# A change to a kernel

A Trainium2 kernel in raw Bass. Each change is traced through the code before it is run; then its result is given, and at the end why.

## The inputs

From the reference program:

~~~python
kernel_name = 'mk_xattn_ffn_d2_seqx_r4_d2b562'
~~~

The reference program's inputs, by name, type and shape:

~~~text
x: float32 [16, 128, 256]
ctx_1024: float32 [16, 128, 256]
L0_xattn_Wq: float32 [256, 256]
L0_xattn_Wk: float32 [256, 256]
L0_xattn_Wv: float32 [256, 256]
L0_xattn_Wo: float32 [256, 256]
L0_ffn_ln1_g: float32 [256]
L0_ffn_ln1_b: float32 [256]
L0_ffn_w1: float32 [1024, 256]
L0_ffn_b1: float32 [1024]
L0_ffn_ln2_g: float32 [1024]
L0_ffn_ln2_b: float32 [1024]
L0_ffn_w2: float32 [256, 1024]
L0_ffn_b2: float32 [256]
L1_xattn_ifgate_w: float32 [16, 768]
L1_xattn_ifgate_b: float32 [16]
L1_xattn_outnorm_w: float32 [256]
L1_ffn_weight: float32 [256, 256]
L1_ffn_gate_w: float32 [8, 256]
L1_ffn_lora_U: float32 [8, 16, 256]
L1_ffn_lora_V: float32 [8, 256, 16]
~~~

## The kernel

This version passes the check below. Parts that the changes do not touch are left out, as marked.

~~~python
from contextlib import ExitStack
import concourse.bass as bass
from concourse import mybir
F32 = mybir.dt.float32
BF16 = mybir.dt.bfloat16
ALU = mybir.AluOpType
ACT = mybir.ActivationFunctionType
AX_X = mybir.AxisListType.X
NB, S, D = 16, 128, 256
KC = D // 128
H0, DH0 = 16, 16
H1, DH1 = 8, 32
F = 1024
FC = F // 128
E, R = 8, 16
ER = E * R
NM = D + ER + E
EPS = 1e-5
MAGIC = 12582912.0
PARTS = 3
STACK = 6 * DH0
LOADED = 7 * 16
STORED = 2 * 16
GP = 2
NG = NB // GP
class Turn:
    def __init__(self, b, slot, used):
        self.b, self.slot, self.used = b, slot, used
def peeled(t, n, unroll, stages):
    return [Turn(b, b % unroll, b // unroll) if 0 <= b < n else None for b in range(t, t - stages, -1)]
def pipeline(eng, n, unroll, stages, turn, head=4, first=0, tail=True):
    for t in range(first, n + stages - 1 if tail else n):
        turn(*peeled(t, n, unroll, stages))
def done(eng, sem, at, count, per=1, extra=0):
    if isinstance(at.b, int) and per * (at.b + count) + extra <= 0:
        return
    eng.wait_ge(sem, (at.b + count) * per + extra)
class Chain:
    def __init__(self, eng, sem, per):
        self.eng, self.sem, self.per = eng, sem, per
    def start(self, at):
        self.base, self.n = at.b * self.per, 0
# ... lines 43 to 46 left out
    def link(self, ins):
        self.eng.wait_ge(self.sem, self.mark(ins))
    def end(self):
        assert self.n == self.per, (self.n, self.per)
def build(nc, A):
    ctx = ExitStack()
    with ctx:
        def sb(name, shape, dt=F32):
            return ctx.enter_context(nc.sbuf_tensor(name, shape, dt))
        def sem(name):
            return ctx.enter_context(nc.semaphore(name))
        scr_q = nc.dram_tensor("scr_q", [NG, PARTS, GP, 128, KC * S], BF16, kind="Internal").ap()
        scr_k = nc.dram_tensor("scr_k", [NG, PARTS, GP, 128, KC * S], BF16, kind="Internal").ap()
        X = sb("X", [128, NB, D])
        CTXT = sb("CTXT", [128, KC, NB * S])
        QT = sb("QT", [128, KC, NB * S])
# ... lines 63 to 67 left out
        wg = sb("wg", [128, 2 * KC + KC, 2 * H1])
# ... lines 69 to 72 left out
        gbias = rows[:, 4 * D + 3 * F:]
        identf = sb("identf", [128, 128]); identb = sb("identb", [128, 128], BF16)
        upper = sb("upper", [128, 128]); maskb = sb("maskb", [128, 128], BF16)
        onesf = sb("onesf", [128, 128]); mhalf = sb("mhalf", [128, H1])
        sel = sb("sel", [128, PARTS, NB, 4, H1], BF16)
# ... lines 78 to 80 left out
        spare = sb("spare", [128, 2])
# ... lines 82 to 99 left out
        PS = ctx.enter_context(nc.psum_tensor("PS", [128, 8, 512], F32))
# ... lines 101 to 128 left out
        h2T = sb("h2T", [128, FC, S], BF16)
# ... lines 130 to 137 left out
        sm3 = [sb(f"sm3_{i}", [128, 4]) for i in range(2)]
# ... lines 139 to 143 left out
        n3 = sb("n3", [128, D])
        PRET = w1f[:].rearrange("p c n -> p (c n)")[0:2 * H1, :]
# ... lines 146 to 154 left out
        b_m2 = sem("b_down_done"); b_n3 = sem("b_n3_ready"); b_t3 = sem("b_n3_transposed")
        b_QT = sem("b_QT_ready"); b_pre = sem("b_gates_projected"); b_PRE = sem("b_gates_ready")
        b_x = sem("b_x_updated")
        Ig = sb("Ig", [128, NB, H1]); spg = sb("spg", [128, NB, H1])
        eg = sb("eg", [128, NB, H1]); ug = sb("ug", [128, NB, H1])
        dg = sb("dg", [128, NB, H1]); th = sb("th", [128, NB, 2 * H1])
        preg = sb("preg", [128, NB, 2 * H1])
        aT = sb("aT", [128, S]); nMT = sb("nMT", [128, S]); MT = sb("MT", [128, S])
        resg = sb("resg", [128, 2, S])
        part = [sb(f"gpart{i}", [128, PARTS, S], BF16) for i in range(2)]
        APARTS = sb("APARTS", [128, 4, S], BF16); MPARTS = sb("MPARTS", [128, 4, S], BF16)
        Mt = sb("Mt", [128, 128]); EM = sb("EM", [128, NB, H1])
        g = sem("g_vector_chain"); g_tp = sem("g_gates_transposed"); g_pre = sem("g_pre_ready")
        g_th = sem("g_tanh_ready"); g_act = sem("g_scalar_steps"); g_pe = sem("g_sums_ready")
        g_e = sem("g_u_less_one_ready"); g_sel = sem("g_parts_placed"); g_AP = sem("g_a_parts_ready")
        g_a = sem("g_a_parts_chain"); g_m = sem("g_max_parts_chain")
        vx2 = [sb(f"vx2{i}", [128, H1, 64]) for i in range(2)]
        dT = [lnT[i][:].rearrange("p c t -> p (c t)") for i in range(2)]
        smT = [lnb[i][:].rearrange("p c t -> p (c t)") for i in range(2)]
# ... lines 174 to 251 left out
            def turn_a(f, _b, _c):
                if f and not (isinstance(f.b, int) and f.b < 4):
                    if not isinstance(f.b, int) and f.slot == 0:
                        for i in range(2):
                            sp.wait_ge(p_stored[i], NG // 2 * STORED)
                    load_stacks(f)
                if f and isinstance(f.b, int) and 2 <= f.b < 6:
                    load_weights(f.b - 2)
# ... lines 260 to 268 left out
            def turn_cd(n, _a, _b, _c, _e, d):
                if n:
                    load_c(n)
                if d:
                    store_out(d)
# ... lines 274 to 324 left out
            def turn_a(_f, _b, _c, d):
                if d:
                    z = sm1[d.slot % 2]
                    pool.wait_ge(l_w, d.b + 1)
                    gp.tensor_tensor(z[:, 3:4], z[:, 2:3], mhalf[:, 0:1], ALU.pow).then_inc(l_r, 1)
                    pool.wait_ge(l_c, d.b * 7 + 4)
                    gp.tensor_tensor(X[:, d.b, :], X[:, d.b, :], b2r, ALU.add).then_inc(l_xb, 1)
                    if 9 <= d.b < 12:
                        scale_rows(d.b - 9)
# ... lines 334 to 360 left out
            def turn_cd(_n, _a, b, c, _e, _d):
                if b:
                    pool.wait_ge(c_y, b.b + 1)
                    done(pool, c_x, b, -1)
                    gp.tensor_tensor(hv[b.slot % 2], yc[b.slot % 2][:, :, 0:DH1],
                                     gain.rearrange("p (h e) -> p h e", h=H1), ALU.mult).then_inc(c_yg, 1)
                if c:
                    z = smd[c.slot % 2]
                    pool.wait_ge(d_w, c.b + 1)
                    done(pool, d_n, c, -1)
                    gp.tensor_tensor(z[:, 3:4], z[:, 2:3], mhalf[:, 0:1], ALU.pow).then_inc(d_p, 1)
                    pool.wait_ge(d_p, c.b + 1)
                    gp.tensor_tensor(z[:, 5:6], z[:, 4:5], z[:, 3:4], ALU.mult).then_inc(d_r, 1)
                if b:
                    pool.wait_ge(c_ms, b.b + 1)
                    gp.tensor_tensor(rr[b.slot % 2][:], ms[b.slot % 2][:], mhalf[:], ALU.pow).then_inc(c_rr, 1)
            pipeline(pool, NB, 4, 6, turn_cd)
        @block.vector
        def _(dve):
# ... lines 380 to 541 left out
                done(dve, b_gl, b, -1)
                v.scalar_tensor_tensor(out=hb[b.slot], in0=PS[:, 2:4, :].rearrange("p a n -> p (a n)"),
                                       scalar=unit1[:, b.b:b.b + 1], in1=b1r, op0=ALU.mult, op1=ALU.add).then_inc(b_hb, 1)
            q2 = Chain(dve, b_c2, 2)
            q3 = Chain(dve, b_c3, 2)
            q4 = Chain(dve, b_c4, 2)
            def stats2(b, tau):
# ... lines 549 to 569 left out
            def turn_b(tau, _a, b, _p, _q, c, d, _e, _f, _g):
# ... lines 571 to 580 left out
                    q3.end()
                if b:
                    hidden(b)
                if d:
                    q4.start(d)
                    zd = sm4[d.slot % 2]
                    dve.wait_ge(b_m2, d.b + 1)
                    dve.wait_ge(l_xb, d.b + 1)
                    v.scalar_tensor_tensor(out=X[:, d.b, :], in0=PS[:, 0, 0:256], scalar=sm3[d.slot % 2][:, 1:2], in1=X[:, d.b, :],
                                           op0=ALU.mult, op1=ALU.add).then_inc(b_x, 1)
                    dve.wait_ge(b_x, d.b + 1)
                    take_wait(1)
# ... lines 593 to 598 left out
                    stats2(b, tau)
                if b or d:
                    spreads(b, d, tau)
            pipeline(dve, NB, 4, 4, turn_a, tail=False)
            turn_a(*peeled(NB, NB, 4, 4))
            first, last, before_last = Turn(0, 0, 0), Turn(NB - 1, 3, 3), Turn(NB - 2, 2, 3)
            normalise(last)
# ... lines 606 to 612 left out
            centred = ln1_centre(last, ln1_stats(last))
            turn_b(2, *peeled(2, NB, 4, 9))
            ln1_scale(last, centred)
            for tau in range(3, NB + 8):
                turn_b(tau, *peeled(tau, NB, 4, 9))
            gn = [0]
            def link(ins):
                gn[0] += 1
                ins.then_inc(g, 1)
                dve.wait_ge(g, gn[0])
            dve.wait_ge(g_tp, 1)
            v.tensor_tensor(preg[:], PS[:, 0, 0:256].rearrange("p (b n) -> p b n", b=NB),
                            gbias.unsqueeze(1).to_broadcast([128, NB, 2 * H1]), ALU.add).then_inc(g_pre, 1)
            dve.wait_ge(g_th, 1)
            v.tensor_scalar(Ig[:], th[:, :, 0:H1], 15.0, None, ALU.mult)
            invu = preg[:, :, 0:H1]
            dve.wait_ge(g_act, 1)
            link(v.tensor_scalar(ug[:], eg[:], 1.0, None, ALU.add))
            v.tensor_scalar(dg[:], ug[:], -1.0, None, ALU.add).then_inc(g_e, 1)
            link(v.reciprocal(invu, ug[:]))
            dve.wait_ge(g_e, 1)
            link(v.tensor_tensor(dg[:], eg[:], dg[:], ALU.subtract))
            link(v.tensor_tensor(dg[:], dg[:], invu, ALU.mult))
            dve.wait_ge(g_act, 2)
            v.tensor_tensor(spg[:], spg[:], dg[:], ALU.add).then_inc(g_pre, 1)
            dve.wait_ge(g_pe, 1)
            (pa, ra), (pm, rm) = [(part[n], resg[:, n, :]) for n in range(2)]
            link(v.tensor_copy(aT[:], PS[:, 1, 0:128]))
            v.tensor_copy(pa[:, 0, :], aT[:]).then_inc(g_a, 1)
            link(v.tensor_tensor_scan(MT[:], aT[:], aT[:], -3.0e38, ALU.max, ALU.max))
            v.tensor_scalar(nMT[:], MT[:], -1.0, None, ALU.mult).then_inc(g_m, 1)
            dve.wait_ge(g_a, 1)
            v.tensor_tensor(ra, aT[:], pa[:, 0, :], ALU.subtract).then_inc(g_a, 1)
            dve.wait_ge(g_m, 1)
            v.tensor_copy(pm[:, 0, :], nMT[:]).then_inc(g_m, 1)
            dve.wait_ge(g_a, 2)
            v.tensor_copy(pa[:, 1, :], ra).then_inc(g_a, 1)
            dve.wait_ge(g_m, 2)
            v.tensor_tensor(rm, nMT[:], pm[:, 0, :], ALU.subtract).then_inc(g_m, 1)
            dve.wait_ge(g_a, 3)
            v.tensor_tensor(pa[:, 2, :], ra, pa[:, 1, :], ALU.subtract).then_inc(g_a, 1)
            dve.wait_ge(g_m, 3)
            v.tensor_copy(pm[:, 1, :], rm).then_inc(g_m, 1)
            dve.wait_ge(g_m, 4)
            v.tensor_tensor(pm[:, 2, :], rm, pm[:, 1, :], ALU.subtract).then_inc(g_m, 1)
            dve.wait_ge(g_tp, 2)
            link(v.tensor_copy(Mt[:], PS[:, 1, 128:256]))
            v.tensor_tensor(Mt[:], Mt[:], PS[:, 1, 256:384], ALU.subtract).then_inc(g_pre, 1)
            dve.wait_ge(g_sel, 2)
            v.tensor_copy(MPARTS[:], PS[:, 5, :].rearrange("p (g s) -> p g s", g=4)).then_inc(g_pre, 1)
            SC1 = float(DH1) ** -0.5
            k1 = Chain(dve, d_c1, 2)
            k2 = Chain(dve, d_c2, 1)
            cc = Chain(dve, c_ch, 5)
            def turn_cd(_n, a, b, c, _e, d):
                def weights(n):
                    if n == 0:
                        dve.wait_ge(c_s, a.b + 1)
                        done(dve, c_pv, a, 0)
                    dve.wait_ge(c_d, a.b * 2 + n + 1)
                    v.scalar_tensor_tensor(out=smT[n].rearrange("p (j t) -> p j t", j=4),
                                           in0=PS[:, 2:6, n * 128:(n + 1) * 128], scalar=SC1,
                                           in1=dT[n].rearrange("p (j t) -> p j t", j=4),
                                           op0=ALU.mult, op1=ALU.mult).then_inc(c_sm, 1)
# ... lines 677 to 689 left out
                if a:
                    weights(0)
                    weights(1)
                if c:
                    dve.wait_ge(c_yg, c.b + 1)
                    dve.wait_ge(c_rr, c.b + 1)
                    v.tensor_tensor(hv[c.slot % 2], hv[c.slot % 2],
# ... lines 697 to 699 left out
                    if d.b >= 2:
                        dve.wait_ge(d_st[d.slot % 2], d.b // 2 * 16)
                    v.tensor_tensor(outb[d.slot % 2], PS[:, 7, 0:D], X[:, d.b, :], ALU.add).then_inc(d_o, 1)
                if c:
                    dve.wait_ge(c_hd, c.b + 1)
                    v.tensor_tensor(X[:, c.b, :], hd[c.slot % 2][:], X[:, c.b, :], ALU.add).then_inc(c_x, 1)
                if b:
                    cc.start(b)
                    yb_l = yc[b.slot % 2][:, :, DH1]
                    dve.wait_ge(c_y, b.b + 1)
                    b_neg = cc.mark(v.scalar_tensor_tensor(out=den[:, :, 0], in0=yb_l, scalar=-1.0, in1=EM[:, b.b, :],
                                                           op0=ALU.mult, op1=ALU.max))
                if c:
                    k1.start(c)
# ... lines 714 to 742 left out
                    v.scalar_tensor_tensor(out=ms[b.slot % 2][:], in0=den[:, :, 0], scalar=1.0 / DH1, in1=den[:, :, 3],
                                           op0=ALU.mult, op1=ALU.add).then_inc(c_ms, 1)
                    cc.end()
            pipeline(dve, NB, 4, 6, turn_cd)
        @block.scalar
        def _(act):
            s = nc.scalar
# ... lines 750 to 778 left out
            def columns(a):
                act.wait_ge(b_t1, a.b + 1)
                done(act, b_m1, a, 0)
                s.activation(hT[:].rearrange("p c t -> p (c t)"), PS[:, 4, 0:256], ACT.Copy, bias=-MAGIC).then_inc(b_hT, 1)
# ... lines 783 to 786 left out
                def exp(hg):
                    act.wait_ge(a_s2, b.b * 4 + hg + 1)
                    done(act, a_pv, b, -1, 4, hg + 1)
                    s.activation(pT[:, hg, :], PS[:, hg % 2, :], ACT.Exp, scale=float(DH0) ** -0.5).then_inc(a_e, 1)
# ... lines 791 to 815 left out
            def gelu(b):
                act.wait_ge(b_hb, b.b + 1)
                done(act, b_n2, b, -1)
                s.activation(gl[b.slot], hb[b.slot], ACT.Gelu, scale=wmean[:, 0:1]).then_inc(b_gl, 1)
            def turn_b(tau, a, b, p, _q, c, d, e, f, g):
                if d:
                    act.wait_ge(b_t8, d.b + 1)
                    done(act, b_m2, d, 0)
# ... lines 824 to 826 left out
                    columns(a)
                if g:
                    act.wait_ge(b_pre, g.b + 1)
                    s.activation(PRET[:, g.b * S:(g.b + 1) * S], PS[0:2 * H1, 1, 0:S], ACT.Copy).then_inc(b_PRE, 1)
                if c:
                    if c.b == 0:
                        act.wait_ge(s_tern, 2)
                    act.wait_ge(b_s3, c.b + 1)
                    done(act, b_t8, c, 0)
                    s.activation(u2, n2[c.slot], ACT.Copy, scale=sm3[c.slot % 2][:, 3:4], bias=MAGIC).then_inc(b_u2, 1)
                if f:
                    act.wait_ge(b_t3, f.b + 1)
                    s.activation(QT[:, :, f.b * S:(f.b + 1) * S], PS[:, 7, 0:256].rearrange("p (c t) -> p c t", c=KC),
                                 ACT.Copy).then_inc(b_QT, 1)
# ... lines 841 to 844 left out
                    done(act, b_u2, p, -1)
                    s.activation(n2[p.slot], gl[p.slot], ACT.Identity, scale=rs23[tau % 2][:, 0:1],
                                 bias=sh23[tau % 2][:, 0:1]).then_inc(b_n2, 1)
                if e:
                    act.wait_ge(b_sh, tau - 1)
                    done(act, b_t3, e, 0)
                    s.activation(n3[:], X[:, e.b, :], ACT.Identity, scale=rs23[tau % 2][:, 1:2],
                                 bias=sh23[tau % 2][:, 1:2]).then_inc(b_n3, 1)
            turn_a(*peeled(NB, NB, 4, 5))
            columns(Turn(1, 1, 0))
            gelu(Turn(0, 0, 0))
            turn_a(*peeled(NB + 1, NB, 4, 5))
            turn_b(2, *peeled(2, NB, 4, 9))
            turn_a(*peeled(NB + 2, NB, 4, 5))
            turn_b(3, *peeled(3, NB, 4, 9))
            turn_a(*peeled(NB + 3, NB, 4, 5))
            for tau in range(4, NB + 8):
                turn_b(tau, *peeled(tau, NB, 4, 9))
            act.wait_ge(g_pre, 1)
            s.activation(th[:], preg[:], ACT.Tanh, scale=1.0 / 15.0).then_inc(g_th, 1)
            act.wait_ge(g_th, 1)
            s.activation(eg[:], th[:, :, H1:2 * H1], ACT.Exp, scale=-15.0).then_inc(g_act, 1)
            act.wait_ge(g, 1)
            s.activation(spg[:], ug[:], ACT.Ln).then_inc(g_act, 1)
            act.wait_ge(g_sel, 1)
            s.activation(APARTS[:], PS[:, 4, :].rearrange("p (g s) -> p g s", g=4), ACT.Copy).then_inc(g_AP, 1)
            act.wait_ge(g_pre, 3)
            s.activation(EM[:].rearrange("p b h -> p (b h)"), Mt[:], ACT.Exp, scale=-1.0).then_inc(g_act, 1)
            def turn_cd(n, a, b, c, e, d):
                def exp(half):
                    act.wait_ge(c_arg, n.b * 2 + half + 1)
                    done(act, c_sm, n, -1, 2, half + 1)
                    s.activation(dT[half], PS[:, half, :], ACT.Exp).then_inc(c_d, 1)
# ... lines 878 to 901 left out
                    act.wait_ge(c_pv, a.b + 1)
                    done(act, c_t4, a, 0)
                    s.activation(yTc[:], PS[:, 6, :], ACT.Copy).then_inc(c_yT, 1)
                if n:
                    exp(1)
                if c:
                    act.wait_ge(d_r, c.b + 1)
                    done(act, d_t, c, 0)
                    s.activation(nd[:], X[:, c.b, :], ACT.Identity, scale=smd[c.slot % 2][:, 3:4],
                                 bias=smd[c.slot % 2][:, 5:6]).then_inc(d_n, 1)
            pipeline(act, NB, 4, 6, turn_cd)
        @block.tensor
        def _(pe):
            t = nc.tensor
# ... lines 916 to 943 left out
            def columns(a):
                if a.b == 0:
                    pe.wait_ge(a_v, NB)
                pe.wait_ge(l_u, a.b + 1)
                done(pe, b_hT, a, 0)
                for i in range(KC):
                    last = t.transpose(PS[:, 4, i * 128:(i + 1) * 128], u1[a.b][:, i * 128:(i + 1) * 128], identf[:])
                last.then_inc(b_t1, 1)
# ... lines 952 to 1042 left out
                                        start=(kc == 0), stop=(kc == KC - 1))
                    last.then_inc(a_o, 1)
            pipeline(pe, NB, 4, 3, turn_a, head=8, tail=False)
            def turn_b(a, _b, _p, _q, c, d, _e, f, _g):
                if a:
                    columns(a)
                if f:
                    if f.b == 0:
                        pe.wait_ge(a_x, NB)
                    pe.wait_ge(b_n3, f.b + 1)
                    done(pe, b_QT, f, 0)
                    for i in range(KC):
                        last = t.transpose(PS[:, 7, i * 128:(i + 1) * 128], n3[:, i * 128:(i + 1) * 128], identf[:])
                    last.then_inc(b_t3, 1)
                if d:
                    if d.b == 0:
                        pe.wait_ge(s_tern, 2)
                        pe.wait_ge(a_e, 4 * NB)
                    pe.wait_ge(b_h2T, d.b + 1)
                    done(pe, b_x, d, 0)
                    for i in range(FC):
                        last = t.matmul(PS[:, 0, 0:256], h2T[:, i, :], w2q[:, i, :], start=(i == 0), stop=(i == FC - 1))
                    last.then_inc(b_m2, 1)
                if c:
                    if c.b == 0:
                        pe.wait_ge(a_yT, NB)
                        pe.wait_ge(a_y, NB)
# ... lines 1070 to 1075 left out
                if f:
                    if f.b == 0:
                        pe.wait_ge(s_wq, 6)
                    pe.wait_ge(b_QT, f.b + 1)
                    done(pe, b_PRE, f, 0)
                    for i in range(2 * KC):
                        src = QT if i < KC else CTXT
                        last = t.matmul(PS[0:2 * H1, 1, 0:S], wg[:, i, :], src[:, i % KC, f.b * S:(f.b + 1) * S],
                                        start=(i == 0), stop=(i == 2 * KC - 1))
                    last.then_inc(b_pre, 1)
                if a:
                    up(a)
            turn_a(*peeled(NB, NB, 4, 3))
            columns(Turn(1, 1, 0))
            turn_a(*peeled(NB + 1, NB, 4, 3))
            for tau in range(2, NB + 8):
                turn_b(*peeled(tau, NB, 4, 9))
            pe.wait_ge(b_PRE, NB)
            for b in range(NB):
                last = t.transpose(PS[:, 0, b * 16:(b + 1) * 16], PRET[:, b * S:(b + 1) * S], identf[0:16, 0:16])
            last.then_inc(g_tp, 1)
            If = Ig[:].rearrange("p b h -> p (b h)"); spf = spg[:].rearrange("p b h -> p (b h)")
            pe.wait_ge(g_pre, 2)
            t.matmul(PS[:, 1, 0:128], If, identf[:], start=True, stop=False)
            t.matmul(PS[:, 1, 0:128], spf, upper[:], start=False, stop=True)
            t.matmul(PS[:, 1, 256:384], upper[:], spf, start=True, stop=True).then_inc(g_pe, 1)
            pe.wait_ge(g, 6)
            t.transpose(PS[:, 1, 128:256], MT[:], identf[:]).then_inc(g_tp, 1)
            for n, parts_ready, steps in ((0, g_a, 4), (1, g_m, 5)):
                pe.wait_ge(parts_ready, steps)
                for q in range(4):
                    for k in range(PARTS):
                        last = t.matmul(PS[:, 4 + n, q * 128:(q + 1) * 128],
                                        sel[:, k, 4 * q:4 * q + 4].rearrange("p b s h -> p (b s h)"), part[n][:, k, :],
                                        start=(k == 0), stop=(k == PARTS - 1))
                last.then_inc(g_sel, 1)
            def turn_cd(n, a, b, _c, e, d):
                def log_d(half):
                    if n.b == 0 and half == 0:
                        pe.wait_ge(g_AP, 1)
                        pe.wait_ge(g_pre, 4)
                    done(pe, c_d, n, -1, 2, half + 1)
                    if half == 0:
                        done(pe, c_y, n, -1)
# ... lines 1120 to 1136 left out
                    last.then_inc(c_t4, 1)
                if a:
                    done(pe, c_sm, a, 0, 2)
                    for c in range(KC):
                        for j in range(4):
                            rows32 = slice(32 * j, 32 * j + 32)
                            last = t.matmul(PS[:, 2 + j, c * 128:(c + 1) * 128], CTXT[rows32, c, a.b * S:(a.b + 1) * S],
# ... lines 1144 to 1154 left out
                    t.transpose(PS[:, 6, 0:128], gt[:], identf[:]).then_inc(d_gt, 1)
                if n:
                    log_d(0)
                if d:
                    pe.wait_ge(d_gT, d.b + 1)
                    t.matmul(PS[:, 7, 0:D], gtT[:], wlv[:], start=False, stop=True, skip_group_check=True).then_inc(d_l, 1)
                if a:
# ... lines 1162 to 1165 left out
                                        vx2[a.slot % 2][:, h, :], smT[h // 4][:, (h % 4) * 128:(h % 4 + 1) * 128],
                                        start=True, stop=True)
                    last.then_inc(c_pv, 1)
                if n:
                    log_d(1)
                if e:
                    pe.wait_ge(d_xT, e.b + 1)
                    done(pe, d_o, e, 0)
                    for kc in range(KC):
                        last = t.matmul(PS[:, 7, 0:NM], xT[:, kc, :], wd[:, kc, :], start=(kc == 0), stop=(kc == KC - 1))
                    last.then_inc(d_m, 1)
            pipeline(pe, NB, 4, 6, turn_cd)
def kernel(**inputs):
    import numpy as np
    import concourse.bacc as bacc
# ... lines 1181 to 1201 left out
    aps = {k: nc.dram_tensor("in_" + k, v.shape, mybir.dt.from_np(v.dtype), kind="ExternalInput").ap() for k, v in arrays.items()}
    aps["out"] = nc.dram_tensor("out", [NB, S, D], F32, kind="ExternalOutput").ap()
# ... lines 1204 to 1206 left out
~~~

## The check

Each version is built for the chip and then run in the instruction-level simulator with its race detector on. The run must end, and the outputs must be finite and agree with the reference within bounds. A version can fail by a data race, a semaphore race, a deadlock, NaN or inf, wrong values, a read of memory that it has not written, or a refusal by the build. The simulator fills memory that was never written with NaN and refuses most reads of bytes that still belong to an earlier tile.

## Change 1, to the kernel above

~~~diff
--- before.py
+++ after.py
@@ -155,19 +155,23 @@
         b_m2 = sem("b_down_done"); b_n3 = sem("b_n3_ready"); b_t3 = sem("b_n3_transposed")
         b_QT = sem("b_QT_ready"); b_pre = sem("b_gates_projected"); b_PRE = sem("b_gates_ready")
         b_x = sem("b_x_updated")
-        Ig = sb("Ig", [128, NB, H1]); spg = sb("spg", [128, NB, H1])
-        eg = sb("eg", [128, NB, H1]); ug = sb("ug", [128, NB, H1])
-        dg = sb("dg", [128, NB, H1]); th = sb("th", [128, NB, 2 * H1])
-        preg = sb("preg", [128, NB, 2 * H1])
-        aT = sb("aT", [128, S]); nMT = sb("nMT", [128, S]); MT = sb("MT", [128, S])
-        resg = sb("resg", [128, 2, S])
-        part = [sb(f"gpart{i}", [128, PARTS, S], BF16) for i in range(2)]
-        APARTS = sb("APARTS", [128, 4, S], BF16); MPARTS = sb("MPARTS", [128, 4, S], BF16)
-        Mt = sb("Mt", [128, 128]); EM = sb("EM", [128, NB, H1])
+        HB = NB // 2
+        Ig = sb("Ig", [128, HB, H1]); spg = sb("spg", [128, HB, H1])
+        eg = sb("eg", [128, HB, H1]); ug = sb("ug", [128, HB, H1]); invu = sb("invu", [128, HB, H1])
+        dg = sb("dg", [128, HB, H1]); th = sb("th", [128, HB, 2 * H1])
+        preg = sb("preg", [128, HB, 2 * H1]); e2 = sb("e2", [128, HB, 2 * H1])
+        aT = sb("aT", [64, S]); nMT = sb("nMT", [64, S]); MT = sb("MT", [64, S])
+        resg = sb("resg", [64, 2, S]); Fs = sb("Fs", [128, HB * H1])
+        part = [sb(f"gpart{i}", [64, PARTS, S], BF16) for i in range(2)]
+        AM = sb("AM", [128, 2, 4, S], BF16)
+        APARTS, MPARTS = AM[:, 0], AM[:, 1]
+        warm = sb("warm", [128, 1]); Mt = sb("Mt", [128, HB * H1]); EM = sb("EM", [128, NB, H1])
         g = sem("g_vector_chain"); g_tp = sem("g_gates_transposed"); g_pre = sem("g_pre_ready")
-        g_th = sem("g_tanh_ready"); g_act = sem("g_scalar_steps"); g_pe = sem("g_sums_ready")
-        g_e = sem("g_u_less_one_ready"); g_sel = sem("g_parts_placed"); g_AP = sem("g_a_parts_ready")
-        g_a = sem("g_a_parts_chain"); g_m = sem("g_max_parts_chain")
+        g_e2 = sem("g_exp_of_pre_ready"); g_th = sem("g_tanh_ready"); g_eg = sem("g_exp_ready"); g_ug = sem("g_u_ready")
+        g_dg = sem("g_u_less_one_ready"); g_ln = sem("g_log_ready"); g_sp = sem("g_softplus_ready")
+        g_sum = sem("g_sums_ready"); g_F = sem("g_sums_copied"); g_MT = sem("g_max_ready"); g_mt = sem("g_max_transposed")
+        g_sel = sem("g_parts_placed"); g_A = sem("g_placed_parts_copied"); g_d = sem("g_floor_argument_ready")
+        g_EM = sem("g_floor_ready"); g_a = sem("g_a_parts_chain"); g_m = sem("g_max_parts_chain")
         vx2 = [sb(f"vx2{i}", [128, H1, 64]) for i in range(2)]
         dT = [lnT[i][:].rearrange("p c t -> p (c t)") for i in range(2)]
         smT = [lnb[i][:].rearrange("p c t -> p (c t)") for i in range(2)]
@@ -542,6 +546,67 @@
                 done(dve, b_gl, b, -1)
                 v.scalar_tensor_tensor(out=hb[b.slot], in0=PS[:, 2:4, :].rearrange("p a n -> p (a n)"),
                                        scalar=unit1[:, b.b:b.b + 1], in1=b1r, op0=ALU.mult, op1=ALU.add).then_inc(b_hb, 1)
+            gn = [0]
+            def link(ins):
+                gn[0] += 1
+                ins.then_inc(g, 1)
+                dve.wait_ge(g, gn[0])
+            def biased(x, bank):
+                dve.wait_ge(g_tp, x + 1)
+                v.tensor_tensor(preg[:], PS[:, bank, 0:128].rearrange("p (b n) -> p b n", b=HB),
+                                gbias.unsqueeze(1).to_broadcast([128, HB, 2 * H1]), ALU.add).then_inc(g_pre, 1)
+            def capped(x):
+                dve.wait_ge(g_e2, x + 1)
+                link(v.tensor_scalar(e2[:], e2[:], 1e30, 1.0, ALU.min, ALU.add))
+                link(v.reciprocal(e2[:], e2[:]))
+                v.tensor_scalar(th[:], e2[:], -2.0, 1.0, ALU.mult, ALU.add).then_inc(g_th, 1)
+                dve.wait_ge(g_th, x + 1)
+                v.tensor_scalar(Ig[:], th[:, :, 0:H1], 15.0, None, ALU.mult)
+            def softplus(x):
+                dve.wait_ge(g_eg, x + 1)
+                v.tensor_scalar(ug[:], eg[:], 1.0, None, ALU.add).then_inc(g_ug, 1)
+                dve.wait_ge(g_ug, x + 1)
+                v.tensor_scalar(dg[:], ug[:], -1.0, None, ALU.add).then_inc(g_dg, 1)
+                link(v.reciprocal(invu[:], ug[:]))
+                dve.wait_ge(g_dg, x + 1)
+                link(v.tensor_tensor(dg[:], eg[:], dg[:], ALU.subtract))
+                link(v.tensor_tensor(dg[:], dg[:], invu[:], ALU.mult))
+            def softplus_end(x):
+                dve.wait_ge(g_ln, x + 1)
+                v.tensor_tensor(spg[:], spg[:], dg[:], ALU.add).then_inc(g_sp, 1)
+            def sums_copied(x, bank):
+                dve.wait_ge(g_sum, x + 1)
+                v.tensor_copy(Fs[:], PS[:, bank, 256:320])
+                v.tensor_copy(aT[:], PS[0:64, bank, 0:128]).then_inc(g_F, 1)
+                dve.wait_ge(g_F, x + 1)
+            def gate_parts(x):
+                (pa, ra), (pm, rm) = [(part[n], resg[:, n, :]) for n in range(2)]
+                a0, m0 = 4 * x, 5 * x
+                v.tensor_copy(pa[:, 0, :], aT[:]).then_inc(g_a, 1)
+                v.tensor_tensor_scan(MT[:], aT[:], aT[:], -3.0e38, ALU.max, ALU.max).then_inc(g_MT, 1)
+                dve.wait_ge(g_MT, x + 1)
+                v.tensor_scalar(nMT[:], MT[:], -1.0, None, ALU.mult).then_inc(g_m, 1)
+                dve.wait_ge(g_a, a0 + 1)
+                v.tensor_tensor(ra, aT[:], pa[:, 0, :], ALU.subtract).then_inc(g_a, 1)
+                dve.wait_ge(g_m, m0 + 1)
+                v.tensor_copy(pm[:, 0, :], nMT[:]).then_inc(g_m, 1)
+                dve.wait_ge(g_a, a0 + 2)
+                v.tensor_copy(pa[:, 1, :], ra).then_inc(g_a, 1)
+                dve.wait_ge(g_m, m0 + 2)
+                v.tensor_tensor(rm, nMT[:], pm[:, 0, :], ALU.subtract).then_inc(g_m, 1)
+                dve.wait_ge(g_a, a0 + 3)
+                v.tensor_tensor(pa[:, 2, :], ra, pa[:, 1, :], ALU.subtract).then_inc(g_a, 1)
+                dve.wait_ge(g_m, m0 + 3)
+                v.tensor_copy(pm[:, 1, :], rm).then_inc(g_m, 1)
+                dve.wait_ge(g_m, m0 + 4)
+                v.tensor_tensor(pm[:, 2, :], rm, pm[:, 1, :], ALU.subtract).then_inc(g_m, 1)
+            def placed(x, bank):
+                dve.wait_ge(g_sel, x + 1)
+                v.tensor_copy(AM[:, :, 2 * x:2 * x + 2, :],
+                              PS[:, bank, :].rearrange("p (n q s) -> p n q s", n=2, q=2)).then_inc(g_A, 1)
+            def floor_argument(x, bank):
+                dve.wait_ge(g_mt, x + 1)
+                v.tensor_tensor(Mt[:], PS[:, bank, 0:64], Fs[:], ALU.subtract).then_inc(g_d, 1)
             q2 = Chain(dve, b_c2, 2)
             q3 = Chain(dve, b_c3, 2)
             q4 = Chain(dve, b_c4, 2)
@@ -581,12 +646,21 @@
                     q3.end()
                 if b:
                     hidden(b)
+                if tau == NB:
+                    biased(0, 4)
+                elif tau == NB + 1:
+                    capped(0)
+                elif tau == NB + 2:
+                    softplus_end(0)
+                elif tau == NB + 3:
+                    placed(0, 2)
+                    floor_argument(0, 3)
                 if d:
                     q4.start(d)
                     zd = sm4[d.slot % 2]
                     dve.wait_ge(b_m2, d.b + 1)
                     dve.wait_ge(l_xb, d.b + 1)
-                    v.scalar_tensor_tensor(out=X[:, d.b, :], in0=PS[:, 0, 0:256], scalar=sm3[d.slot % 2][:, 1:2], in1=X[:, d.b, :],
+                    v.scalar_tensor_tensor(out=X[:, d.b, :], in0=PS[:, 0 if d.b < NB - 3 else 4, 0:256], scalar=sm3[d.slot % 2][:, 1:2], in1=X[:, d.b, :],
                                            op0=ALU.mult, op1=ALU.add).then_inc(b_x, 1)
                     dve.wait_ge(b_x, d.b + 1)
                     take_wait(1)
@@ -599,6 +673,11 @@
                     stats2(b, tau)
                 if b or d:
                     spreads(b, d, tau)
+                if tau == NB + 1:
+                    softplus(0)
+                elif tau == NB + 2:
+                    sums_copied(0, 3)
+                    gate_parts(0)
             pipeline(dve, NB, 4, 4, turn_a, tail=False)
             turn_a(*peeled(NB, NB, 4, 4))
             first, last, before_last = Turn(0, 0, 0), Turn(NB - 1, 3, 3), Turn(NB - 2, 2, 3)
@@ -613,58 +692,13 @@
             centred = ln1_centre(last, ln1_stats(last))
             turn_b(2, *peeled(2, NB, 4, 9))
             ln1_scale(last, centred)
-            for tau in range(3, NB + 8):
+            for tau in range(3, NB + 5):
                 turn_b(tau, *peeled(tau, NB, 4, 9))
-            gn = [0]
-            def link(ins):
-                gn[0] += 1
-                ins.then_inc(g, 1)
-                dve.wait_ge(g, gn[0])
-            dve.wait_ge(g_tp, 1)
-            v.tensor_tensor(preg[:], PS[:, 0, 0:256].rearrange("p (b n) -> p b n", b=NB),
-                            gbias.unsqueeze(1).to_broadcast([128, NB, 2 * H1]), ALU.add).then_inc(g_pre, 1)
-            dve.wait_ge(g_th, 1)
-            v.tensor_scalar(Ig[:], th[:, :, 0:H1], 15.0, None, ALU.mult)
-            invu = preg[:, :, 0:H1]
-            dve.wait_ge(g_act, 1)
-            link(v.tensor_scalar(ug[:], eg[:], 1.0, None, ALU.add))
-            v.tensor_scalar(dg[:], ug[:], -1.0, None, ALU.add).then_inc(g_e, 1)
-            link(v.reciprocal(invu, ug[:]))
-            dve.wait_ge(g_e, 1)
-            link(v.tensor_tensor(dg[:], eg[:], dg[:], ALU.subtract))
-            link(v.tensor_tensor(dg[:], dg[:], invu, ALU.mult))
-            dve.wait_ge(g_act, 2)
-            v.tensor_tensor(spg[:], spg[:], dg[:], ALU.add).then_inc(g_pre, 1)
-            dve.wait_ge(g_pe, 1)
-            (pa, ra), (pm, rm) = [(part[n], resg[:, n, :]) for n in range(2)]
-            link(v.tensor_copy(aT[:], PS[:, 1, 0:128]))
-            v.tensor_copy(pa[:, 0, :], aT[:]).then_inc(g_a, 1)
-            link(v.tensor_tensor_scan(MT[:], aT[:], aT[:], -3.0e38, ALU.max, ALU.max))
-            v.tensor_scalar(nMT[:], MT[:], -1.0, None, ALU.mult).then_inc(g_m, 1)
-            dve.wait_ge(g_a, 1)
-            v.tensor_tensor(ra, aT[:], pa[:, 0, :], ALU.subtract).then_inc(g_a, 1)
-            dve.wait_ge(g_m, 1)
-            v.tensor_copy(pm[:, 0, :], nMT[:]).then_inc(g_m, 1)
-            dve.wait_ge(g_a, 2)
-            v.tensor_copy(pa[:, 1, :], ra).then_inc(g_a, 1)
-            dve.wait_ge(g_m, 2)
-            v.tensor_tensor(rm, nMT[:], pm[:, 0, :], ALU.subtract).then_inc(g_m, 1)
-            dve.wait_ge(g_a, 3)
-            v.tensor_tensor(pa[:, 2, :], ra, pa[:, 1, :], ALU.subtract).then_inc(g_a, 1)
-            dve.wait_ge(g_m, 3)
-            v.tensor_copy(pm[:, 1, :], rm).then_inc(g_m, 1)
-            dve.wait_ge(g_m, 4)
-            v.tensor_tensor(pm[:, 2, :], rm, pm[:, 1, :], ALU.subtract).then_inc(g_m, 1)
-            dve.wait_ge(g_tp, 2)
-            link(v.tensor_copy(Mt[:], PS[:, 1, 128:256]))
-            v.tensor_tensor(Mt[:], Mt[:], PS[:, 1, 256:384], ALU.subtract).then_inc(g_pre, 1)
-            dve.wait_ge(g_sel, 2)
-            v.tensor_copy(MPARTS[:], PS[:, 5, :].rearrange("p (g s) -> p g s", g=4)).then_inc(g_pre, 1)
             SC1 = float(DH1) ** -0.5
             k1 = Chain(dve, d_c1, 2)
             k2 = Chain(dve, d_c2, 1)
             cc = Chain(dve, c_ch, 5)
-            def turn_cd(_n, a, b, c, _e, d):
+            def turn_cd(t, _n, a, b, c, _e, d):
                 def weights(n):
                     if n == 0:
                         dve.wait_ge(c_s, a.b + 1)
@@ -690,6 +724,16 @@
                 if a:
                     weights(0)
                     weights(1)
+                if t == 4:
+                    biased(1, 1)
+                elif t == 5:
+                    capped(1)
+                elif t == 6:
+                    softplus_end(1)
+                elif t == 7:
+                    placed(1, 1)
+                elif t == 8:
+                    floor_argument(1, 1)
                 if c:
                     dve.wait_ge(c_yg, c.b + 1)
                     dve.wait_ge(c_rr, c.b + 1)
@@ -700,6 +744,8 @@
                     if d.b >= 2:
                         dve.wait_ge(d_st[d.slot % 2], d.b // 2 * 16)
                     v.tensor_tensor(outb[d.slot % 2], PS[:, 7, 0:D], X[:, d.b, :], ALU.add).then_inc(d_o, 1)
+                if t == 6:
+                    sums_copied(1, 1)
                 if c:
                     dve.wait_ge(c_hd, c.b + 1)
                     v.tensor_tensor(X[:, c.b, :], hd[c.slot % 2][:], X[:, c.b, :], ALU.add).then_inc(c_x, 1)
@@ -707,6 +753,8 @@
                     cc.start(b)
                     yb_l = yc[b.slot % 2][:, :, DH1]
                     dve.wait_ge(c_y, b.b + 1)
+                    if b.b % HB == 0:
+                        dve.wait_ge(g_EM, b.b // HB + 1)
                     b_neg = cc.mark(v.scalar_tensor_tensor(out=den[:, :, 0], in0=yb_l, scalar=-1.0, in1=EM[:, b.b, :],
                                                            op0=ALU.mult, op1=ALU.max))
                 if c:
@@ -743,7 +791,12 @@
                     v.scalar_tensor_tensor(out=ms[b.slot % 2][:], in0=den[:, :, 0], scalar=1.0 / DH1, in1=den[:, :, 3],
                                            op0=ALU.mult, op1=ALU.add).then_inc(c_ms, 1)
                     cc.end()
-            pipeline(dve, NB, 4, 6, turn_cd)
+                if t == 5:
+                    softplus(1)
+                elif t == 6:
+                    gate_parts(1)
+            for t in range(1, NB + 5):
+                turn_cd(t, *peeled(t, NB, 4, 6))
         @block.scalar
         def _(act):
             s = nc.scalar
@@ -817,6 +870,18 @@
                 act.wait_ge(b_hb, b.b + 1)
                 done(act, b_n2, b, -1)
                 s.activation(gl[b.slot], hb[b.slot], ACT.Gelu, scale=wmean[:, 0:1]).then_inc(b_gl, 1)
+            def exp_of_pre(x):
+                act.wait_ge(g_pre, x + 1)
+                s.activation(e2[:], preg[:], ACT.Exp, scale=2.0 / 15.0).then_inc(g_e2, 1)
+            def exp_gate(x):
+                act.wait_ge(g_th, x + 1)
+                s.activation(eg[:], th[:, :, H1:2 * H1], ACT.Exp, scale=-15.0).then_inc(g_eg, 1)
+            def log_gate(x):
+                act.wait_ge(g_ug, x + 1)
+                s.activation(spg[:], ug[:], ACT.Ln).then_inc(g_ln, 1)
+            def floors(x):
+                act.wait_ge(g_d, x + 1)
+                s.activation(EM[:, x * HB:(x + 1) * HB, :].rearrange("p b h -> p (b h)"), Mt[:], ACT.Exp, scale=-1.0).then_inc(g_EM, 1)
             def turn_b(tau, a, b, p, _q, c, d, e, f, g):
                 if d:
                     act.wait_ge(b_t8, d.b + 1)
@@ -827,13 +892,15 @@
                     columns(a)
                 if g:
                     act.wait_ge(b_pre, g.b + 1)
-                    s.activation(PRET[:, g.b * S:(g.b + 1) * S], PS[0:2 * H1, 1, 0:S], ACT.Copy).then_inc(b_PRE, 1)
+                    s.activation(PRET[:, g.b * S:(g.b + 1) * S], PS[0:2 * H1, 7, 256:256 + S], ACT.Copy).then_inc(b_PRE, 1)
                 if c:
                     if c.b == 0:
                         act.wait_ge(s_tern, 2)
                     act.wait_ge(b_s3, c.b + 1)
                     done(act, b_t8, c, 0)
                     s.activation(u2, n2[c.slot], ACT.Copy, scale=sm3[c.slot % 2][:, 3:4], bias=MAGIC).then_inc(b_u2, 1)
+                if tau == NB + 1:
+                    exp_gate(0)
                 if f:
                     act.wait_ge(b_t3, f.b + 1)
                     s.activation(QT[:, :, f.b * S:(f.b + 1) * S], PS[:, 7, 0:256].rearrange("p (c t) -> p c t", c=KC),
@@ -845,11 +912,19 @@
                     done(act, b_u2, p, -1)
                     s.activation(n2[p.slot], gl[p.slot], ACT.Identity, scale=rs23[tau % 2][:, 0:1],
                                  bias=sh23[tau % 2][:, 0:1]).then_inc(b_n2, 1)
+                if tau == NB:
+                    exp_of_pre(0)
                 if e:
                     act.wait_ge(b_sh, tau - 1)
                     done(act, b_t3, e, 0)
                     s.activation(n3[:], X[:, e.b, :], ACT.Identity, scale=rs23[tau % 2][:, 1:2],
                                  bias=sh23[tau % 2][:, 1:2]).then_inc(b_n3, 1)
+                if tau == NB + 1:
+                    log_gate(0)
+                elif tau == NB + 2:
+                    s.activation(warm[:], mhalf[:, 0:1], ACT.Exp)
+                elif tau == NB + 3:
+                    floors(0)
             turn_a(*peeled(NB, NB, 4, 5))
             columns(Turn(1, 1, 0))
             gelu(Turn(0, 0, 0))
@@ -858,19 +933,9 @@
             turn_a(*peeled(NB + 2, NB, 4, 5))
             turn_b(3, *peeled(3, NB, 4, 9))
             turn_a(*peeled(NB + 3, NB, 4, 5))
-            for tau in range(4, NB + 8):
+            for tau in range(4, NB + 4):
                 turn_b(tau, *peeled(tau, NB, 4, 9))
-            act.wait_ge(g_pre, 1)
-            s.activation(th[:], preg[:], ACT.Tanh, scale=1.0 / 15.0).then_inc(g_th, 1)
-            act.wait_ge(g_th, 1)
-            s.activation(eg[:], th[:, :, H1:2 * H1], ACT.Exp, scale=-15.0).then_inc(g_act, 1)
-            act.wait_ge(g, 1)
-            s.activation(spg[:], ug[:], ACT.Ln).then_inc(g_act, 1)
-            act.wait_ge(g_sel, 1)
-            s.activation(APARTS[:], PS[:, 4, :].rearrange("p (g s) -> p g s", g=4), ACT.Copy).then_inc(g_AP, 1)
-            act.wait_ge(g_pre, 3)
-            s.activation(EM[:].rearrange("p b h -> p (b h)"), Mt[:], ACT.Exp, scale=-1.0).then_inc(g_act, 1)
-            def turn_cd(n, a, b, c, e, d):
+            def turn_cd(t, n, a, b, c, e, d):
                 def exp(half):
                     act.wait_ge(c_arg, n.b * 2 + half + 1)
                     done(act, c_sm, n, -1, 2, half + 1)
@@ -902,6 +967,8 @@
                     act.wait_ge(c_pv, a.b + 1)
                     done(act, c_t4, a, 0)
                     s.activation(yTc[:], PS[:, 6, :], ACT.Copy).then_inc(c_yT, 1)
+                if t == 5:
+                    exp_gate(1)
                 if n:
                     exp(1)
                 if c:
@@ -909,7 +976,18 @@
                     done(act, d_t, c, 0)
                     s.activation(nd[:], X[:, c.b, :], ACT.Identity, scale=smd[c.slot % 2][:, 3:4],
                                  bias=smd[c.slot % 2][:, 5:6]).then_inc(d_n, 1)
-            pipeline(act, NB, 4, 6, turn_cd)
+                if t == 4:
+                    exp_of_pre(1)
+                elif t == 5:
+                    log_gate(1)
+                elif t == 8:
+                    floors(1)
+            for t in range(4):
+                turn_cd(t, *peeled(t, NB, 4, 6))
+                tau = NB + 4 + t
+                turn_b(tau, *peeled(tau, NB, 4, 9))
+            for t in range(4, NB + 5):
+                turn_cd(t, *peeled(t, NB, 4, 6))
         @block.tensor
         def _(pe):
             t = nc.tensor
@@ -1043,26 +1121,65 @@
                                         start=(kc == 0), stop=(kc == KC - 1))
                     last.then_inc(a_o, 1)
             pipeline(pe, NB, 4, 3, turn_a, head=8, tail=False)
-            def turn_b(a, _b, _p, _q, c, d, _e, f, _g):
+            def gate_columns(x, bank):
+                pe.wait_ge(b_PRE, HB * (x + 1))
+                for i in range(HB):
+                    at = (x * HB + i) * S
+                    last = t.transpose(PS[:, bank, i * 16:(i + 1) * 16], PRET[:, at:at + S], identf[0:16, 0:16])
+                last.then_inc(g_tp, 1)
+            def gate_sums(x, bank):
+                If = Ig[:].rearrange("p b h -> p (b h)"); spf = spg[:].rearrange("p b h -> p (b h)")
+                pe.wait_ge(g_sp, x + 1)
+                t.matmul(PS[0:64, bank, 0:128], If, identf[:], start=True, stop=False)
+                t.matmul(PS[0:64, bank, 0:128], spf, upper[:], start=False, stop=True)
+                t.matmul(PS[:, bank, 256:320], upper[:], spf, start=True, stop=True).then_inc(g_sum, 1)
+            def place_parts(x, bank):
+                pe.wait_ge(g_a, 4 * (x + 1))
+                pe.wait_ge(g_m, 5 * (x + 1))
+                for n in range(2):
+                    for q in range(2):
+                        for k in range(PARTS):
+                            last = t.matmul(PS[:, bank, (2 * n + q) * 128:(2 * n + q + 1) * 128],
+                                            sel[0:64, k, 4 * q:4 * q + 4].rearrange("p b s h -> p (b s h)"), part[n][:, k, :],
+                                            start=(k == 0), stop=(k == PARTS - 1))
+                last.then_inc(g_sel, 1)
+            def max_columns(x, bank):
+                pe.wait_ge(g_MT, x + 1)
+                t.transpose(PS[:, bank, 0:64], MT[:], identf[0:64, 0:64]).then_inc(g_mt, 1)
+            def turn_b(tau, a, _b, _p, _q, c, d, _e, f, _g):
+                if tau == NB:
+                    pe.wait_ge(b_hT, NB)
+                    gate_columns(0, 4)
                 if a:
                     columns(a)
-                if f:
-                    if f.b == 0:
-                        pe.wait_ge(a_x, NB)
-                    pe.wait_ge(b_n3, f.b + 1)
-                    done(pe, b_QT, f, 0)
-                    for i in range(KC):
-                        last = t.transpose(PS[:, 7, i * 128:(i + 1) * 128], n3[:, i * 128:(i + 1) * 128], identf[:])
-                    last.then_inc(b_t3, 1)
                 if d:
                     if d.b == 0:
                         pe.wait_ge(s_tern, 2)
                         pe.wait_ge(a_e, 4 * NB)
                     pe.wait_ge(b_h2T, d.b + 1)
                     done(pe, b_x, d, 0)
+                    if d.b == NB - 3:
+                        pe.wait_ge(g_pre, 1)
+                    bank = 0 if d.b < NB - 3 else 4
                     for i in range(FC):
-                        last = t.matmul(PS[:, 0, 0:256], h2T[:, i, :], w2q[:, i, :], start=(i == 0), stop=(i == FC - 1))
+                        last = t.matmul(PS[:, bank, 0:256], h2T[:, i, :], w2q[:, i, :], start=(i == 0), stop=(i == FC - 1))
                     last.then_inc(b_m2, 1)
+                if f:
+                    if f.b == 0:
+                        pe.wait_ge(a_x, NB)
+                    pe.wait_ge(b_n3, f.b + 1)
+                    done(pe, b_PRE, f, 0)
+                    for i in range(KC):
+                        last = t.transpose(PS[:, 7, i * 128:(i + 1) * 128], n3[:, i * 128:(i + 1) * 128], identf[:])
+                    last.then_inc(b_t3, 1)
+                if tau == NB + 2:
+                    pe.wait_ge(b_hb, NB)
+                    gate_sums(0, 3)
+                elif tau == NB + 3:
+                    place_parts(0, 2)
+                    pe.wait_ge(g_F, 1)
+                    max_columns(0, 3)
+                    turn_cd(0, *peeled(0, NB, 4, 6))
                 if c:
                     if c.b == 0:
                         pe.wait_ge(a_yT, NB)
@@ -1077,43 +1194,17 @@
                     if f.b == 0:
                         pe.wait_ge(s_wq, 6)
                     pe.wait_ge(b_QT, f.b + 1)
-                    done(pe, b_PRE, f, 0)
                     for i in range(2 * KC):
                         src = QT if i < KC else CTXT
-                        last = t.matmul(PS[0:2 * H1, 1, 0:S], wg[:, i, :], src[:, i % KC, f.b * S:(f.b + 1) * S],
+                        last = t.matmul(PS[0:2 * H1, 7, 256:256 + S], wg[:, i, :], src[:, i % KC, f.b * S:(f.b + 1) * S],
                                         start=(i == 0), stop=(i == 2 * KC - 1))
                     last.then_inc(b_pre, 1)
                 if a:
                     up(a)
-            turn_a(*peeled(NB, NB, 4, 3))
-            columns(Turn(1, 1, 0))
-            turn_a(*peeled(NB + 1, NB, 4, 3))
-            for tau in range(2, NB + 8):
-                turn_b(*peeled(tau, NB, 4, 9))
-            pe.wait_ge(b_PRE, NB)
-            for b in range(NB):
-                last = t.transpose(PS[:, 0, b * 16:(b + 1) * 16], PRET[:, b * S:(b + 1) * S], identf[0:16, 0:16])
-            last.then_inc(g_tp, 1)
-            If = Ig[:].rearrange("p b h -> p (b h)"); spf = spg[:].rearrange("p b h -> p (b h)")
-            pe.wait_ge(g_pre, 2)
-            t.matmul(PS[:, 1, 0:128], If, identf[:], start=True, stop=False)
-            t.matmul(PS[:, 1, 0:128], spf, upper[:], start=False, stop=True)
-            t.matmul(PS[:, 1, 256:384], upper[:], spf, start=True, stop=True).then_inc(g_pe, 1)
-            pe.wait_ge(g, 6)
-            t.transpose(PS[:, 1, 128:256], MT[:], identf[:]).then_inc(g_tp, 1)
-            for n, parts_ready, steps in ((0, g_a, 4), (1, g_m, 5)):
-                pe.wait_ge(parts_ready, steps)
-                for q in range(4):
-                    for k in range(PARTS):
-                        last = t.matmul(PS[:, 4 + n, q * 128:(q + 1) * 128],
-                                        sel[:, k, 4 * q:4 * q + 4].rearrange("p b s h -> p (b s h)"), part[n][:, k, :],
-                                        start=(k == 0), stop=(k == PARTS - 1))
-                last.then_inc(g_sel, 1)
-            def turn_cd(n, a, b, _c, e, d):
+            def turn_cd(turn, n, a, b, _c, e, d):
                 def log_d(half):
-                    if n.b == 0 and half == 0:
-                        pe.wait_ge(g_AP, 1)
-                        pe.wait_ge(g_pre, 4)
+                    if n.b % HB == 0 and half == 0:
+                        pe.wait_ge(g_A, n.b // HB + 1)
                     done(pe, c_d, n, -1, 2, half + 1)
                     if half == 0:
                         done(pe, c_y, n, -1)
@@ -1137,6 +1228,9 @@
                     last.then_inc(c_t4, 1)
                 if a:
                     done(pe, c_sm, a, 0, 2)
+                    if a.b == 0:
+                        pe.wait_ge(g_d, 1)
+                        pe.wait_ge(b_x, NB)
                     for c in range(KC):
                         for j in range(4):
                             rows32 = slice(32 * j, 32 * j + 32)
@@ -1155,6 +1249,14 @@
                     t.transpose(PS[:, 6, 0:128], gt[:], identf[:]).then_inc(d_gt, 1)
                 if n:
                     log_d(0)
+                if turn in (4, 7, 8):
+                    pe.wait_ge(d_xT, e.b + 1)
+                    if turn == 4:
+                        gate_columns(1, 1)
+                    elif turn == 7:
+                        place_parts(1, 1)
+                    else:
+                        max_columns(1, 1)
                 if d:
                     pe.wait_ge(d_gT, d.b + 1)
                     t.matmul(PS[:, 7, 0:D], gtT[:], wlv[:], start=False, stop=True, skip_group_check=True).then_inc(d_l, 1)
@@ -1166,6 +1268,17 @@
                                         vx2[a.slot % 2][:, h, :], smT[h // 4][:, (h % 4) * 128:(h % 4 + 1) * 128],
                                         start=True, stop=True)
                     last.then_inc(c_pv, 1)
+                if turn == 6:
+                    pe.wait_ge(d_xT, e.b + 1)
+                    gate_sums(1, 1)
+                if turn == 4:
+                    pe.wait_ge(g_pre, 2)
+                elif turn == 6:
+                    pe.wait_ge(g_F, 2)
+                elif turn == 7:
+                    pe.wait_ge(g_A, 2)
+                elif turn == 8:
+                    pe.wait_ge(g_d, 2)
                 if n:
                     log_d(1)
                 if e:
@@ -1174,7 +1287,16 @@
                     for kc in range(KC):
                         last = t.matmul(PS[:, 7, 0:NM], xT[:, kc, :], wd[:, kc, :], start=(kc == 0), stop=(kc == KC - 1))
                     last.then_inc(d_m, 1)
-            pipeline(pe, NB, 4, 6, turn_cd)
+            turn_a(*peeled(NB, NB, 4, 3))
+            columns(Turn(1, 1, 0))
+            turn_a(*peeled(NB + 1, NB, 4, 3))
+            for tau in range(2, NB + 4):
+                turn_b(tau, *peeled(tau, NB, 4, 9))
+            for turn in range(1, NB + 5):
+                if turn < 4:
+                    tau = NB + 3 + turn
+                    turn_b(tau, *peeled(tau, NB, 4, 9))
+                turn_cd(turn, *peeled(turn, NB, 4, 6))
 def kernel(**inputs):
     import numpy as np
     import concourse.bacc as bacc
~~~

### Trace

1. The diff in order.
 - Allocations: gate tiles shrink to HB = 8 batches; `aT`, `nMT`, `MT`, `resg`, `part` take 64 partitions. `invu`, `e2`, `Fs`, `warm` and `AM` are new, with `APARTS`/`MPARTS` as views of `AM`. The semaphores are renamed and split.
 - Vector helpers `biased`, `capped`, `softplus`, `softplus_end`, `sums_copied`, `gate_parts`, `placed`, `floor_argument` are added.
 - Vector `turn_b`: the half-0 steps at tau 16 to 19; the down product is read from bank 4 for d.b >= 13; the loop ends at tau 20.
 - Vector `turn_cd`: half-1 steps at t 4 to 8, `g_EM` wait, range 1 to 20.
 - Scalar: exp-based tanh, four helpers, PRET read from bank 7 columns 256:384, and turn_b(20..23) interleaved with turn_cd(0..3).
 - Tensor: helpers, d before f, gate projection in bank 7, down product in bank 4 for the last three, turn_cd(0) inside turn_b(19), turn_b(20..22) before turn_cd(1..3), and bank 1 for half 1.

2. Pipeline indices. `peeled(tau, NB, 4, 9)` gives a=tau, b=tau-1, p=tau-2, c=tau-4, d=tau-5, e=tau-6, f=tau-7, g=tau-8. Vector's last need is d=15 at tau 20, and `range(3, NB + 5)` ends there. Tensor's last is f=15 at tau 22, reached by turn 3. Scalar's last is g=15 at tau 23, reached at t=3. No iteration is lost.

3. Bank 7 now holds n3 transposes (0:256) and the projection (256:384). Can the second `start=True` harm the first? The matmul follows `pe.wait_ge(b_QT, f.b + 1)`, so Scalar has read the transposes. The next transpose follows `done(pe, b_PRE, f, 0)`, so PRET of f-1 has been read. As a bound, f=12 at tau 19 needs b_PRE 12, made by g=11 early in Scalar's tau 19. Neither a bank conflict nor a cycle appears.

4. Half 0, columns. Tensor tau 16 waits `b_hT` 16 and `b_PRE` 8 (g=7, Scalar tau 15), then writes bank 4. `biased(0, 4)` reads it and raises g_pre to 1. Tensor's d=13 at tau 18 writes bank 4 only after `pe.wait_ge(g_pre, 1)`. Later trips in bank 4 are ordered by `done(pe, b_x, d, 0)`, and Vector's read uses the same d.b test.

5. Half 0, scalar exchange. Scalar tau 16 makes g_e2=1; Vector tau 17 `capped` makes g_th=1; Scalar tau 17 makes g_eg=1 before its f, p and e work; Vector's end of tau 17 makes g_ug=1; Scalar's end of tau 17 makes g_ln=1; Vector tau 18 makes g_sp=1. Could Scalar's tail wait at tau 17 close a ring? The printed Vector work before `softplus(0)` needs Tensor d=12, which needs b_h2T 13 from the start of Scalar tau 17. That is before the wait, so no ring is seen.

6. Sums. `gate_sums(0, 3)` waits `b_hb` 16, meaning hidden(15) has read bank 3, and g_sp 1. Ig has no increment of its own; it is an earlier Vector instruction than the one raising g_sp, and Vector's queue is strict FIFO with several held chains between. Shapes: Ig [128,64] as stationary gives 64 rows; `upper` with spf gives [128,64] at 256:320. The start flag of the last product comes after the first group has closed.

7. Tau 19. `place_parts(0, 2)` waits g_a 4 and g_m 5, both from `gate_parts(0)`. Bank 2 is free by b_hb 16. Max columns enter bank 3 after g_F 1; the Fs copy precedes the aT copy that raises g_F. `turn_cd(0)` then waits g_A 1, made by `placed(0, 2)`, which needs only g_sel 1. Scalar's `floors(0)` waits g_d 1, also within reach.

8. Placement values. Local rows are b*8+h for b 0..7, so `sel[0:64, k, 4q:4q+4]` with q 0,1 places local quartets, provided sel's layout is the one the passing product implies. Column groups n,q go to `AM[:, n, 2x+q, :]`, so global group 2x+q equals b//4. The copy is [128,2,2,128] on both sides.

9. Banks 0 and 1 in the overlap. Bank 0's last down product is d=12; d=13 waited b_x 13 at tau 18, before log_d(0) at tau 19. Bank 1 has lost its projection. Banks 2 to 5 are first written by a=0 after g_d 1 and b_x 16. The u2 transposes' bank is in omitted lines; Scalar's d=15 read of them precedes b_h2T 16, which d=15 needs before b_x 16.

10. Interleaving. Scalar runs cd(0), b(20), cd(1), b(21), cd(2), b(22), cd(3), b(23). Tensor runs b(20), cd(1), b(21), cd(2), b(22), cd(3). Tensor b(21) needs b_n3 15 (Scalar tau 20) and b_PRE 14 (g=13, tau 21), reached after Scalar cd(1), which needs Tensor cd(1), already issued. The same holds one turn later: b_PRE 15 comes in Scalar b(22). The last read, g=15, needs b_pre 16 from Tensor b(22). Vector's last spreads serve e=15 at tau 21 through b_sh 20.

11. Half 1 in bank 1 at turn 4. Has Scalar's exp(1) of n=3 read bank 1 before `gate_columns(1, 1)`? The c_d 8 wait of `log_d(1)` comes after it. But `b_PRE` 16 is needed first; g=15 runs in Scalar b(23), after cd(3) with exp(1), and Scalar is strict FIFO. This orders the write after that read of bank 1 and also frees bank 7 before e=0's product.

12. Turns 6, 7, 8 wait d_xT 3, 4, 5. nd of c=2, 3, 4 is Scalar work of turns 5, 6, 7, behind exp(1) of the same turn. The transposes and xT copy are omitted, but xT ready for e can only follow its nd. The printed Vector and Pool cd signatures leave e unused, and after Scalar's exp(1) only nd and the gate steps are printed, so no printed line puts the xT copy behind it.

13. Before log_d(1), Tensor waits g_pre 2, g_F 2, g_A 2 and g_d 2 at turns 4, 6, 7, 8. Vector provides each after weights of the same turn, whose c_s is made earlier by Tensor. At t=6 `sums_copied` follows d, which needs d_l 2, issued before. Scalar's exp_of_pre(1) is last in t=4; Vector waits for it at t=5. No ring.

14. Reuse for x=1. preg: Vector passed g_e2 1. e2: Scalar passed g_th 1. th: g_eg 1. spg and Ig: PE reads ended by g_sum 1. part: g_sel 1. MT: g_mt 1. Mt: `g_EM` 1 waited at b=0, t=2, before t=8. AM groups 2 and 3 are disjoint from those n<8 read; n=8 waits g_A 2. EM for b=8 at t=10 waits g_EM 2, made at t=8.

15. Same-engine chains in `capped`, `softplus` and `gate_parts` have a wait between each producer and its immediate reader. tanh as 1-2/(exp(2x/15)+1) is finite, capped at 1e30. `warm` is never read. GpSimd gets no PSUM operand, all new PSUM writes are fp32, and no width exceeds a bank. `link` in Vector's `turn_b` scope still sees semaphore g.

16. Omitted: load_c's waits, aliases of phase-CD buffers with FFN buffers, Scalar's middle part, log_d's tail. A hidden alias or load wait could break the new overlap; no printed line shows one.

17. Weighing: no fault follows from the printed lines. The riskiest new access is the bank 1 write of `gate_columns(1, 1)`, ordered after exp(1) of n=3 by `pe.wait_ge(b_PRE, HB * (x + 1))`. Next is bank 4 at d=13, closed by `pe.wait_ge(g_pre, 1)`. The forecast is a pass, with residual risk of a race or hang through the omitted lines.

Verdict before the run: it passes the check (chance of passing: 77 in 100).

### Result

The version passed the check. It also gave the right result on a Trainium2 chip.

## Why change 1 passed

A near version failed with a data race:

~~~text
RaceCondition: Single-core race (core 0)
WRITE(spare) without proper synchronization with prior op WRITE(spare) which is Activation instruction #287, but this WRITE is only synchronized with Activation instructions through #282.
Prior Instruction I-3701 : ACT Activation out=[dt.float32@spare_set+1:[[2, 128], [1, 1]]] in=[dt.float32@mhalf_set:[[8, 128], [1, 1]], 0, 1, 0] func=ActivationFunctionType.Exp 
Current Instruction I-2107 : DVE Memset wait:S[b_x_updated]>=14 out=[dt.float32@spare_set+1:[[2, 128], [1, 1]]] mode=Const constant=0 
~~~

From that version to this one:

~~~diff
--- before.py
+++ after.py
@@ -166,5 +166,5 @@
         AM = sb("AM", [128, 2, 4, S], BF16)
         APARTS, MPARTS = AM[:, 0], AM[:, 1]
-        Mt = sb("Mt", [128, HB * H1]); EM = sb("EM", [128, NB, H1])
+        warm = sb("warm", [128, 1]); Mt = sb("Mt", [128, HB * H1]); EM = sb("EM", [128, NB, H1])
         g = sem("g_vector_chain"); g_tp = sem("g_gates_transposed"); g_pre = sem("g_pre_ready")
         g_e2 = sem("g_exp_of_pre_ready"); g_th = sem("g_tanh_ready"); g_eg = sem("g_exp_ready"); g_ug = sem("g_u_ready")
@@ -923,5 +923,5 @@
                     log_gate(0)
                 elif tau == NB + 2:
-                    s.activation(spare[:, 1:2], mhalf[:, 0:1], ACT.Exp)
+                    s.activation(warm[:], mhalf[:, 0:1], ACT.Exp)
                 elif tau == NB + 3:
                     floors(0)
~~~

At `tau == NB + 2` (tau 18), Scalar runs a dummy `Exp` that increments no semaphore. Its result is discarded, so nothing waits for it, and its destination must be bytes that no other engine touches without an ordering. `s.activation(warm[:], mhalf[:, 0:1], ACT.Exp)` writes a new tile, `warm = sb("warm", [128, 1])`, and no other printed line names it.

The near version differed only there: it wrote `spare[:, 1:2]`. The message names that column twice. The prior writer is ACT I-3701, the `Exp` from `mhalf`, Activation instruction #287. The current one is DVE Memset I-2107 on `spare_set+1`, ordered with Activation only through #282. Its wait, `b_x_updated` >= 14, equals `dve.wait_ge(b_x, d.b + 1)` for d.b = 13, which is also tau 18. The memset's own source line is left out. Nothing made Vector wait for the dummy's completion.

The rule comes from the message: two engines' writes to the same bytes need an ordering, even when the value is unused. The Trainium skill's "Trainium Architecture — The Big Picture" agrees that engines run in parallel unless a semaphore stands between them.

The printed bank hand-overs also have closing waits, such as `pe.wait_ge(g_pre, 1)` for bank 4 and `pe.wait_ge(d_xT, e.b + 1)` for bank 1.

The trace in hindsight. The forecast was right. Steps 3, 4, 6, 7, 9, 11 and 12 carry PSUM hand-overs; recounted, d=13 falls at tau 18, the c_d wait at n=4 in `log_d(1)` is 8, and the d_xT waits at turns 6, 7, 8 are 3, 4, 5.

Step 15 touched the near version's place with "`warm` is never read". True, but it asked nothing about other writers of the dummy's destination, the hazard the near run shows.

Steps 8, 9, 12 and 16 rested partly on left-out lines: the layout of `sel`, the u2 transposes' bank, the xT copy, and aliases or load waits. The passing run settles these for the simulator's program; the separate chip run gave the right result.

To carry over. When a change adds a dummy activation whose result is discarded and which signals no semaphore, check every other writer and reader of its destination column on other engines, not only whether the result is read.
